# A change to a kernel

A Trainium2 kernel in raw Bass. Each change is traced through the code before it is run; then its result is given, and at the end why.

## The reference

~~~python
import numpy as np
import jax
import jax.numpy as jnp
def _softmax(x, axis=-1):
    return jax.nn.softmax(x, axis=axis)
def _gelu(x):
    return jax.nn.gelu(x, approximate=True)
def _silu(x):
    return jax.nn.silu(x)
def _sigmoid(x):
    return jax.nn.sigmoid(x)
def _layernorm(x, axis=-1, eps=1e-05):
    m = jnp.mean(x, axis=axis, keepdims=True)
    v = jnp.var(x, axis=axis, keepdims=True)
    return (x - m) / jnp.sqrt(v + eps)
def _scatter_add(tgt, idx, src, axis=0):
    return tgt.at[idx].add(src)
def _segment_sum(src, seg, n):
    return jax.ops.segment_sum(src, seg, n)
kernel_name = 'mk_adaln_ffn_d1_seqx_r4_291817'
def setup_inputs(seed: int=0):
    np.random.seed(seed)
    _w = jnp.asarray
    def _rec_inputs():
        import jax
        import jax.numpy as jnp
        _rk = jax.random.key(seed)
        x = 7.22e-05 + 1 * jax.random.normal(jax.random.fold_in(_rk, 1), (2, 1024, 256), jnp.float32)
        _lenS = 1024 - jax.random.randint(jax.random.fold_in(_rk, 7), (2,), 0, max(1, 1024 // 4) + 1, jnp.int32)
        _lenS2 = 1024 - jax.random.randint(jax.random.fold_in(_rk, 8), (2,), 0, max(1, 1024 // 4) + 1, jnp.int32)
        cond_8 = jax.random.uniform(jax.random.fold_in(_rk, 11), (2, 8), jnp.float32, 0.0, 0.999837)
        return (x, cond_8)
    x, cond_8 = _rec_inputs()
    def _L0_cond_setup():
        import jax, jax.numpy as jnp
        import numpy as np
        key = jax.random.key(seed)
        k1, k2, k3, k4, k5 = jax.random.split(key, 5)
        B, N, T, O, G = (32, 64, 256, 256, 8)
        x = jax.random.normal(k1, (B, N, T), dtype=jnp.float32)
        y = jax.random.uniform(k2, (B, G), dtype=jnp.float32)
        weight = jax.random.normal(k3, (G, O, T), dtype=jnp.float32) * (1.0 / np.sqrt(T))
        mask = jax.random.uniform(k4, (O, T), dtype=jnp.float32)
        bias = jax.random.normal(k5, (O,), dtype=jnp.float32)
        return {'x': x, 'y': y, 'weight': weight, 'mask': mask, 'bias': bias}
    _L0_cond_all = _L0_cond_setup()
    _L0_cond_in = {k: v for k, v in _L0_cond_all.items() if k in ('weight', 'mask', 'bias')}
    del _L0_cond_all
    def _L0_ffn_setup():
        import jax, jax.numpy as jnp
        import numpy as np
        B, S, D, H, E = (4, 512, 256, 1024, 8)
        key = jax.random.key(seed)
        ks = jax.random.split(key, 8)
        s_d = 1.0 / np.sqrt(D)
        s_h = 1.0 / np.sqrt(H)
        return {'x': jax.random.normal(ks[0], (B, S, D), dtype=jnp.float32), 'gate_w': jax.random.uniform(ks[1], (E, D), jnp.float32, -s_d, s_d), 'gate_b': jax.random.uniform(ks[2], (E,), jnp.float32, -s_d, s_d), 'w1': jax.random.uniform(ks[3], (E, H, D), jnp.float32, -s_d, s_d), 'b1': jax.random.uniform(ks[4], (E, H), jnp.float32, -s_d, s_d), 'w2': jax.random.uniform(ks[5], (E, D, H), jnp.float32, -s_h, s_h), 'b2': jax.random.uniform(ks[6], (E, D), jnp.float32, -s_h, s_h)}
    _L0_ffn_all = _L0_ffn_setup()
    _L0_ffn_in = {k: v for k, v in _L0_ffn_all.items() if k in ('gate_w', 'gate_b', 'w1', 'b1', 'w2', 'b2')}
    del _L0_ffn_all
    return {'x': x, 'cond_8': cond_8, 'L0_cond_weight': _L0_cond_in['weight'], 'L0_cond_mask': _L0_cond_in['mask'], 'L0_cond_bias': _L0_cond_in['bias'], 'L0_ffn_gate_w': _L0_ffn_in['gate_w'], 'L0_ffn_gate_b': _L0_ffn_in['gate_b'], 'L0_ffn_w1': _L0_ffn_in['w1'], 'L0_ffn_b1': _L0_ffn_in['b1'], 'L0_ffn_w2': _L0_ffn_in['w2'], 'L0_ffn_b2': _L0_ffn_in['b2']}
def reference(x, cond_8, L0_cond_weight, L0_cond_mask, L0_cond_bias, L0_ffn_gate_w, L0_ffn_gate_b, L0_ffn_w1, L0_ffn_b1, L0_ffn_w2, L0_ffn_b2):
    import jax
    import jax.numpy as jnp
    def _L0_cond_ref(x, y, weight, mask, bias):
        import jax, jax.numpy as jnp
        import numpy as np
        masked_w = weight * mask[None, :, :]
        w_bot = jnp.einsum('bg,got->bot', y, masked_w)
        return jnp.einsum('bnt,bot->bno', x, w_bot) + bias
    def _L0_ffn_ref(x, gate_w, gate_b, w1, b1, w2, b2):
        import jax, jax.numpy as jnp
        import numpy as np
        B, S, D, H, E = (4, 512, 256, 1024, 8)
        b, s, d = x.shape
        xf = x.reshape(-1, d)
        logits = xf @ gate_w.T + gate_b
        top1 = jnp.argmax(logits, axis=-1)
        out = jnp.zeros_like(xf)
        n_experts = w1.shape[0]
        for e in range(n_experts):
            h = jax.nn.relu(xf @ w1[e].T + b1[e])
            y = h @ w2[e].T + b2[e]
            out = out + jnp.where((top1 == e)[:, None], y, jnp.zeros((), y.dtype))
        return out.reshape(b, s, d)
    x = x + _L0_ffn_ref(_L0_cond_ref(x, cond_8, L0_cond_weight, L0_cond_mask, L0_cond_bias), L0_ffn_gate_w, L0_ffn_gate_b, L0_ffn_w1, L0_ffn_b1, L0_ffn_w2, L0_ffn_b2)
    return x
_drawn_inputs = setup_inputs
def setup_inputs(seed=0):
    import zlib
    import numpy as np
    out = dict(_drawn_inputs(seed))
    spreads = {}
    factors = {'L0_ffn_b1': 4.216, 'L0_ffn_b2': 3.278}
    for name, (base, spread) in spreads.items():
        noise = np.random.default_rng([zlib.crc32(name.encode()), seed]).standard_normal(out[name].shape)
        drawn = base * np.exp(spread * noise) if base else spread * noise
        out[name] = jnp.asarray(drawn.astype(out[name].dtype))
    for name, factor in factors.items():
        out[name] = (out[name] * factor).astype(out[name].dtype)
    return out
~~~

## The kernel

This version passes the check below. Parts that the changes do not touch are left out, as marked.

~~~python
from contextlib import ExitStack
import concourse.bass as bass
from concourse import mybir
ALU = mybir.AluOpType
ACT = mybir.ActivationFunctionType
AX = mybir.AxisListType
F32 = mybir.dt.float32
F16 = mybir.dt.float16
BF16 = mybir.dt.bfloat16
I32 = mybir.dt.int32
P = 128
B, S, D = 2, 1024, 256
E, H, G = 8, 1024, 8
TOK = B * S
TT = TOK // P
TPB = S // P
KD = D // P
KH = H // P
SLOT_TILES = TOK // P + E - 1
ST = SLOT_TILES + 1
NT = SLOT_TILES + 3
CW = KD * D
CH = 1024
CPL = D * H // P // CH
CPE = 2 * CPL
CHUNKS = E * CPE
AHEAD = 4
POOL_SPLITS = 3
LOADED = 2 * CPE
EARLY = 7
PER_TILE = 2
WSCALE = 64.0
RING = 6
GATHERED = 4
HALF = KH * P // 2
SURE = TOK // P
LOOPS = (SURE - 2) // RING
AFTER = 2 + LOOPS * RING
STORES = ((0, 6), (6, 11), (11, 14), (14, 16))
assert POOL_SPLITS == EARLY - AHEAD
X16_PLACE = LOADED + AHEAD
EP = 32
CG = P // EP
FIRST_STORES = 2
XC = S // CG
def build(nc, x_t, x_rows, cond_y, cond_w, cond_mask, cond_bias, gate_t, gate_b, w_all, b1, b2, out):
    both_rows = nc.dram_tensor("both_rows", [TOK, 2 * D], F32, kind="Internal").ap()
    with ExitStack() as ctx:
        def sb(name, shape, dt=F32):
            return ctx.enter_context(nc.sbuf_tensor(name, shape, dt))
        def sem(name):
            return ctx.enter_context(nc.semaphore(name))
        wsp = sb("wsp", [P, (CHUNKS + AHEAD) * 2 * CH], F16)
        def place32(n):
            return wsp[:, bass.ds(n * 2 * CH, 2 * CH)].bitcast(F32)
        def hi_of(n):
            return wsp[:, bass.ds(n * 2 * CH, CH)]
        def lo_of(n):
            return wsp[:, bass.ds(n * 2 * CH + CH, CH)]
        at = (CHUNKS + AHEAD - 2 * CPE) * 2 * CH
        condw = wsp[:, at:at + CPE * 2 * CH].bitcast(F32).rearrange("p (g n) -> p g n", g=G)
        at += CPE * 2 * CH
        xT = wsp[:, at:at + CPE * 2 * CH].bitcast(F32).rearrange("p (k n) -> p k n", k=KD)
        x16 = wsp[:, X16_PLACE * 2 * CH:(X16_PLACE + 4) * 2 * CH].rearrange("p (a k n) -> p a k n", a=2, k=KD)
        stage = sb("stage", [P, TT * D + 5 * CW])
        xf = stage[:, 0:TT * D].rearrange("p (t n) -> p t n", n=D)
        at = TT * D
        wbot = stage[:, at:at + 2 * CW].rearrange("p (b k n) -> p b k n", b=B, k=KD)
        oh_slot = stage[:, at:at + TT * P // 2].bitcast(BF16).rearrange("p (t n) -> p t n", t=TT)
        at += 2 * CW
        w_t = stage[:, at:at + 2 * CW].bitcast(F16).rearrange("p (b a n) -> p b a n", b=B, a=2)
        at += 2 * CW
        mask = stage[:, at:at + CW]
        w1s = stage[:, 0:2 * CPL * CH].bitcast(F16).rearrange("p (b n) -> p b n", b=2)
        hT = sb("hT", [P, 2, 2, KH * P], F16)
        products = hT[:, :, :, :].rearrange("p b a n -> p (b a n)").bitcast(F32).rearrange("p (r n) -> p r n", n=CW)
        tables = hT[:, :, :, :].rearrange("p b a n -> p (b a n)").bitcast(F32)
        taken = [0]
        def table(words):
            taken[0] += words
            assert taken[0] <= 2 * KH * P
            return tables[:, taken[0] - words:taken[0]]
        logits_t = table(B * XC)
        pick = table(TT * E).rearrange("p (t e) -> p t e", e=E)
        per_tile = table(E * TT)
        upto = table(E * TT).rearrange("p (e t) -> p e t", e=E)
        place = table(E * TT).rearrange("p (e t) -> p e t", e=E)
        sel = table(TT * ST).rearrange("p (t n) -> p t n", n=ST)
        tok_rhs = table(TT * ST).bitcast(BF16).rearrange("p (t n) -> p t n", n=2 * ST)
        past = table(NT * E).rearrange("p (t e) -> p t e", e=E)
        b2_all = sb("b2_all", [P, E, D])
        y_all = sb("y_all", [P, B * G])
# ... lines 93 to 100 left out
        before = sb("before", [P, P], BF16)
# ... lines 102 to 104 left out
        tile_no = sb("tile_no", [P, ST])
        tile_at = sb("tile_at", [P, NT])
        usual_goal = sb("usual_goal", [P, NT])
        tok_tile = sb("tok_tile", [P, TT])
        part_no = sb("part_no", [P, 1])
# ... lines 110 to 123 left out
        tok_of_slot = sb("tok_of_slot", [P, ST], I32)
        tile_e = sb("tile_e", [P, NT])
        goal_f = sb("goal_f", [P, 2, NT])
        same = sb("same", [P, NT])
        packed = sb("packed", [P, 4, ST])
        tile_expert = sb("tile_expert", [P, ST], I32)
        tile_plan = sb("tile_plan", [P, ST], I32)
        tiles_used = sb("tiles_used", [P, 2], I32)
        rows_in = sb("rows_in", [P, RING, 2 * D])
        xg, res = rows_in[:, :, 0:D], rows_in[:, :, D:2 * D]
        xs = sb("xs", [P, 2, 2, D], F16)
        psum = ctx.enter_context(nc.psum_tensor("psum", [P, 8, 512], F32))
        ps_prefix = psum[:, 0, 0:E * TT]
# ... lines 137 to 148 left out
        ld_x = [sem(f"ld_x{n}") for n in range(B)]
        ld_chunk = [sem(f"ld_chunk{n}") for n in range(CPE)]
        landed = sem("landed")
        consts = sem("consts")
# ... lines 153 to 177 left out
        lo_pool = sem("lo_pool")
        lo_late = sem("lo_late")
        oh_ready = sem("oh_ready")
        rank_ps = sem("rank_ps")
        dve_step = sem("dve_step")
        tok_rhs_ready = sem("tok_rhs_ready")
        tok_ps = sem("tok_ps")
        experts_known = sem("experts_known")
        routed = sem("routed")
        x_in = [sem(f"x_in{n}") for n in range(RING)]
        x_stored = sem("x_stored")
        stored = [sem(f"stored{n}") for n in range(RING)]
        xT_ps = sem("xT_ps")
        xhi_ready = sem("xhi_ready")
        xlo_ready = sem("xlo_ready")
        w1_ready = sem("w1_ready")
        h_ps = sem("h_ps")
        hhi_ready = sem("hhi_ready")
        hlo_ready = sem("hlo_ready")
        y_ps = sem("y_ps")
        y_ready = sem("y_ready")
        N_CONST = 11
        RANKS_AFTER = 3
        HIGH_AFTER = (7, 12)
        def quarter(q):
            return slice(q * TOK // 4, (q + 1) * TOK // 4)
        def late(i, n):
            return not isinstance(i, int) or i >= n
        class Plan:
            def __init__(self, eng, i):
                word = eng.value_load(tile_plan[0:1, bass.ds(i + 1, 1)], min_val=0, max_val=(1 << 18) - 1)
                self.expert, self.next_expert = word & 7, (word >> 3) & 7
                self.goal, self.next_goal = (word >> 6) & 31, (word >> 11) & 31
                self.same, self.next_same = (word >> 16) & 1, (word >> 17) & 1
        def following_plan(eng, i, plan):
            return None if isinstance(i, int) and i == SLOT_TILES - 1 else Plan(eng, i + 1)
        def split_chunks(eng, split, done, goal):
            more = goal - done
            with eng.If(more > 0):
                with eng.Fori(0, more) as m:
                    split(nc.s_assert_within(done + m, 0, CHUNKS - EARLY - 1, skip_runtime_bounds_check_because=
                                             "done + m < goal, which is at most CHUNKS - EARLY"))
            with eng.Else():
                eng.nop()
        def if_used(eng, used, i, work):
            if not isinstance(i, int) or i < SURE:
                work()
            elif i < SLOT_TILES:
                with eng.If(used > i):
                    work()
                with eng.Else():
                    eng.nop()
        def load_used(eng):
            return eng.value_load(tiles_used[0:1, 1:2], min_val=SURE, max_val=SLOT_TILES)
        def slot_tiles(eng, tile, plans=True):
            plan = tile(0, 0, 0, 1, plans and Plan(eng, 0))
            tile(1, 1, 1, 1, plan)
            with eng.Fori(0, LOOPS) as j:
                plan = plans and Plan(eng, RING * j + 2)
                for u in range(RING):
                    plan = tile(RING * j + 2 + u, u % 2, (2 + u) % RING, j + 1 + (2 + u) // RING, plan)
            plan = plans and Plan(eng, AFTER)
            for i in range(AFTER, SLOT_TILES):
                plan = tile(i, i % 2, i % RING, i // RING + 1, plan)
        block = ctx.enter_context(nc.Block())
        @block.sync
        def _(sp):
# ... lines 245 to 251 left out
            def load_chunk(e, q):
                src = w_all[bass.ds(e, 1), :, q * CH:(q + 1) * CH].rearrange("o p n -> (o p) n")
                sp.dma_start(place32(e * CPE + q + AHEAD), src).then_inc(ld_chunk[q], 16)
            def confirm(q, turn):
                sp.wait_ge(ld_chunk[q], 16 * turn)
                sp.sem_inc(landed, 1)
            def store_rows(n):
                t, end = STORES[n]
                sp.wait_ge(rows_ready, end)
                sp.dma_start(both_rows[t * P:end * P, 0:D].rearrange("(t p) d -> p t d", p=P),
                             xf[:, t:end, :]).then_inc(rows_stored[n], 16)
            for q in range(CPE):
                load_chunk(0, q)
            for e in range(1, LOADED // CPE):
                for q in range(CPE):
                    confirm(q, e)
                    load_chunk(e, q)
            for n in range(len(STORES)):
                store_rows(n)
            for q in range(CPE):
                confirm(q, LOADED // CPE)
            sp.wait_ge(x_in[1], 16)
            sp.wait_ge(wbot0_ready, 1)
            sp.wait_ge(wbot1_ready, 1)
            sp.wait_ge(rows_ps, TT)
            for n in range(len(STORES)):
                sp.wait_ge(rows_stored[n], 16)
            load_chunk(LOADED // CPE, 0)
            load_chunk(LOADED // CPE, 1)
            sp.dma_start(b2_all[:, :, :], b2.partition_broadcast(P)).then_inc(ld_b2, 16)
            with sp.Fori(LOADED // CPE, E - 1) as e:
                for q in range(CPE):
                    confirm(q, e + 1)
                    load_chunk(e + (q + 2) // CPE, (q + 2) % CPE)
            for q in range(CPE):
                confirm(q, E)
                if q + 2 < CPE:
                    load_chunk(E - 1, q + 2)
        @block.gpsimd
        def _(pool):
# ... lines 292 to 299 left out
            for n in range(1, 4):
                pool.wait_ge(product_ready, n + 1)
                g.tensor_tensor(acc, products[:, 0, :] if n == 1 else acc, products[:, n, :], ALU.add).then_inc(cond_sum, 1)
                pool.wait_ge(cond_sum, n)
            g.affine_select(out=before[:, :], in_=ones_h[:, :], compare_op=ALU.is_gt, fill=0.0, base=0,
                            pattern=[[1, P]], channel_multiplier=-1).then_inc(consts, 1)
            def iota(t, pattern, base=0, cm=0):
                g.iota(t, pattern, base=base, channel_multiplier=cm,
                       allow_small_or_imprecise_dtypes=True).then_inc(consts, 1)
# ... lines 309 to 314 left out
            iota(usual_goal[:, :], [[PER_TILE, NT]], base=-2 * PER_TILE)
            g.memset(same[:, :], 0.0).then_inc(consts, 1)
            g.memset(rows_in[:, :, :], 0.0).then_inc(pool_step, 1)
            for q in (0, 1, 3):
# ... lines 319 to 322 left out
            for n in range(POOL_SPLITS):
                pool.wait_ge(hi_ready, n + 1)
                raw = place32(n + AHEAD)
                g.tensor_scalar(raw, raw, WSCALE, 1.0, ALU.mult, ALU.mult).then_inc(raw_scaled, 1)
                pool.wait_ge(raw_scaled, n + 1)
                g.tensor_tensor(lo_of(n), raw, hi_of(n), ALU.subtract).then_inc(lo_pool, 1)
            def token(i):
                return bass.IndirectOffsetOnAxis(ap=tok_of_slot[:, i:i + 1], axis=0)
            def gather(i):
                if i >= RING:
                    pool.wait_ge(stored[i % RING], 16 * (i // RING))
                g.indirect_dma_start(rows_in[:, i % RING, :], None, both_rows, token(i),
                                     bounds_check=TOK - 1, oob_is_err=False).then_inc(x_in[i % RING], 16)
            def scatter(i):
                pool.wait_ge(y_ready, i + 1)
                g.indirect_dma_start(out, token(i), res[:, i % RING, :], None,
                                     bounds_check=TOK - 1, oob_is_err=False).then_inc(stored[i % RING], 16)
            pool.wait_ge(pool_step, 3)
            for n in range(len(STORES)):
# ... lines 342 to 346 left out
            pool.wait_ge(experts_known, 1)
            used = load_used(pool)
            for i in range(SLOT_TILES):
                if_used(pool, used, i + GATHERED, lambda: gather(i + GATHERED))
                if_used(pool, used, i, lambda: scatter(i))
            for i in range(SURE - RING, SLOT_TILES):
                if_used(pool, used, i, lambda: pool.wait_ge(stored[i % RING], 16 * (i // RING + 1)))
        @block.scalar
        def _(act):
# ... lines 356 to 366 left out
            def x_high(q):
                act.wait_ge(ld_x[q // 2], 16)
                part = quarter(q)
                a.copy(x16[:, 0, :, part], xT[:, :, part]).then_inc(x16_hi_ready, 1)
            def w_t_out(b):
                act.wait_ge(wT_ps, b + 1)
                a.mul(w_t[:, b, 0, :], ps_wT[b], WSCALE).then_inc(wT_ready, 1)
            def high(n):
                act.wait_ge(landed, n + 1)
                if n >= AHEAD:
                    act.wait_ge(lo_pool, n - AHEAD + 1)
                a.mul(hi_of(n), place32(n + AHEAD), WSCALE).then_inc(hi_ready, 1)
            act.wait_ge(gate_ps, 1)
            a.copy(gate_w[:, 0, :], ps_gate[0]).then_inc(gate_w_ready, 1)
# ... lines 381 to 398 left out
            def high_late(m):
                act.wait_ge(landed, m + EARLY + 1)
                act.wait_ge(lo_late, m + 1)
                a.mul(hi_of(m + EARLY), place32(m + EARLY + AHEAD), WSCALE).then_inc(hi_ready, 1)
            for n in range(B + len(HIGH_AFTER), EARLY):
                high(n)
            act.wait_ge(experts_known, 1)
            def x_hi(i, b):
                act.wait_ge(xT_ps, i + 1)
                if late(i, 2):
                    act.wait_ge(h_ps, 2 * i - 2)
                for k in range(KD):
                    last = a.activation(xs[:, b, 0, k * P:(k + 1) * P], ps_xT[b][:, k * P:(k + 1) * P], ACT.Identity,
                                        bias=bias_col[:, k:k + 1])
                last.then_inc(xhi_ready, 1)
            def seed_h(i, b, e):
                if late(i, 2):
                    act.wait_ge(hlo_ready, 2 * i - 2)
                a.mul(psum[:, 1 + 2 * b:3 + 2 * b, :].rearrange("p q (c n) -> p (q c) n", n=P),
                      b1_col[:, bass.ds(e * KH, KH)].unsqueeze(2).to_broadcast([P, KH, P]), WSCALE).then_inc(h_seeded, 1)
            def seed_y(i, b, e):
                if late(i, 2):
                    act.wait_ge(y_ready, i - 1)
                a.mul(ps_y[b], b2_all[:, bass.ds(e, 1), :].rearrange("p a n -> p (a n)"),
                      WSCALE * WSCALE).then_inc(y_seeded, 1)
            def h_hi(i, b):
                if late(i, 2):
                    act.wait_ge(y_ps, i - 1)
                for q in range(2):
                    act.wait_ge(h_ps, 2 * i + q + 1)
                    a.activation(hT[:, b, 0, q * HALF:(q + 1) * HALF], ps_h[b][q], ACT.Relu).then_inc(hhi_ready, 1)
            used = load_used(act)
            plan = Plan(act, -1)
            act.wait_ge(ld_b1, 16)
            act.wait_ge(primed, 1)
            seed_h(0, 0, plan.next_expert)
            x_hi(0, 0)
            split_chunks(act, high_late, 0, plan.goal)
            split_chunks(act, high_late, plan.goal, plan.next_goal)
            def tile(i, b, r, turn, plan):
                if_used(act, used, i + 1, lambda: x_hi(i + 1, 1 - b))
                if_used(act, used, i + 2, lambda: split_chunks(act, high_late, plan.goal, plan.next_goal))
                next_plan = following_plan(act, i, plan)
                if_used(act, used, i + 1, lambda: seed_h(i + 1, 1 - b, plan.next_expert))
                if_used(act, used, i, lambda: h_hi(i, b))
                if not late(i, 1):
                    act.wait_ge(ld_b2, 16)
                if_used(act, used, i, lambda: seed_y(i, b, plan.expert))
                return next_plan
            slot_tiles(act, tile)
        @block.vector
        def _(dve):
            v = nc.vector
            step = [0]
            def then(ins):
                ins.then_inc(dve_step, 1)
                step[0] += 1
                dve.wait_ge(dve_step, step[0])
            dve.wait_ge(ld_y, 16)
            acc = wbot[:, 0, :, :].rearrange("p k n -> p (k n)")
            for n in range(G):
                if n % 2 == 0:
                    dve.wait_ge(ld_cw[n // 2], 16)
                if n == 0:
                    then(v.tensor_scalar(acc, condw[:, 0, :], y_all[:, 0:1], None, ALU.mult))
                else:
                    then(v.scalar_tensor_tensor(acc, condw[:, n, :], y_all[:, n:n + 1], acc, ALU.mult, ALU.add))
            dve.wait_ge(ld_mask, 16)
# ... lines 467 to 472 left out
            def logits_t_out(b):
                dve.wait_ge(logits_t_ps, b + 1)
                v.tensor_scalar(logits_t[:, b * XC:(b + 1) * XC], ps_logits_t[b], logit_bias[:, 0:1], None,
                                ALU.add).then_inc(logits_t_ready, 1)
            def x_low(q):
                dve.wait_ge(x16_hi_ready, q + 1)
                part = quarter(q)
                v.tensor_tensor(x16[:, 1, :, part], xT[:, :, part], x16[:, 0, :, part],
                                ALU.subtract).then_inc(x16_lo_ready[q], 1)
            def w_t_low(b):
                dve.wait_ge(wT_ready, b + 1)
                v.scalar_tensor_tensor(w_t[:, b, 1, :], ps_wT[b], WSCALE, w_t[:, b, 0, :],
                                       ALU.mult, ALU.subtract).then_inc(wT_lo_ready, 1)
# ... lines 486 to 493 left out
            def low(n):
                dve.wait_ge(hi_ready, n + 1)
                v.scalar_tensor_tensor(lo_of(n), place32(n + AHEAD), WSCALE, hi_of(n),
                                       ALU.mult, ALU.subtract).then_inc(lo_late, 1)
            def low_late(m):
                dve.wait_ge(hi_ready, m + EARLY + 1)
                v.scalar_tensor_tensor(lo_of(m + EARLY), place32(m + EARLY + AHEAD), WSCALE, hi_of(m + EARLY),
                                       ALU.mult, ALU.subtract).then_inc(lo_late, 1)
            def over_e(t):
                return t.unsqueeze(2).to_broadcast([P, TT, E])
# ... lines 504 to 507 left out
            then(v.tensor_reduce(best[:, :], logits, AX.X, ALU.max))
            then(v.tensor_tensor(pick[:, :, :], logits, over_e(best[:, :]), ALU.is_equal))
            then(v.tensor_tensor(pick[:, :, :], pick[:, :, :], e_bc, ALU.mult))
            then(v.tensor_reduce(first[:, :], pick[:, :, :], AX.X, ALU.min))
            v.tensor_tensor(oh[:, :, :].rearrange("p e t -> p t e"), e_bc, over_e(first[:, :]),
                            ALU.is_equal).then_inc(oh_ready, 1)
            dve.wait_ge(rank_ps, 1)
            then(v.tensor_copy(per_tile[:, :], ps_count))
# ... lines 516 to 536 left out
            then(v.tensor_tensor(sel[:, :, :], tile_no[:, :].unsqueeze(1).to_broadcast([P, TT, ST]),
                                 slot_hi[:, :].unsqueeze(2).to_broadcast([P, TT, ST]), ALU.is_equal))
            v.tensor_scalar(tok_rhs[:, :, 0:ST], sel[:, :, :], part_no[:, 0:1], None, ALU.mult)
            v.tensor_tensor(tok_rhs[:, :, ST:2 * ST], sel[:, :, :],
                            tok_tile[:, :].unsqueeze(2).to_broadcast([P, TT, ST]), ALU.mult).then_inc(tok_rhs_ready, 1)
            for t in range(TT):
                v.tensor_scalar(oh_slot[:, t, :], iota_r[:, :], slot_lo[:, t:t + 1], None, ALU.is_equal).then_inc(tok_rhs_ready, 1)
            dve.wait_ge(tok_ps, 1)
            then(v.tensor_copy(tok_f[:, :], ps_tok))
            then(v.scalar_tensor_tensor(tok_sum[:, :], tok_f[:, ST:2 * ST], float(P), tok_f[:, 0:ST], ALU.mult, ALU.add))
            v.tensor_scalar(tok_of_slot[:, :], tok_sum[:, :], float(TOK), None, ALU.add).then_inc(routed, 1)
            then(v.tensor_tensor(past[:, :, :], ends[:, :].unsqueeze(1).to_broadcast([P, NT, E]),
                                 tile_at[:, :].unsqueeze(2).to_broadcast([P, NT, E]), ALU.is_le))
            then(v.tensor_reduce(tile_e[:, :], past[:, :, :], AX.X, ALU.add))
            then(v.tensor_scalar(tile_e[:, :], tile_e[:, :], float(E - 1), None, ALU.min))
            v.tensor_copy(tile_expert[:, :], tile_e[:, 1:1 + ST])
            then(v.tensor_scalar(goal_f[:, 0, :], tile_e[:, :], float(CPE), float(CPE - EARLY), ALU.mult, ALU.add))
            then(v.tensor_tensor(goal_f[:, 0, :], goal_f[:, 0, :], usual_goal[:, :], ALU.max))
            then(v.tensor_scalar(goal_f[:, 1, :], goal_f[:, 0, :], float(CHUNKS - EARLY), 0.0, ALU.min, ALU.max))
            v.tensor_tensor(same[:, 2:NT], tile_e[:, 2:NT], tile_e[:, 0:NT - 2], ALU.is_equal)
            then(v.tensor_scalar(tiles_used[:, 0:1], ends[:, E - 1:E], 1.0, None, ALU.mult))
            v.tensor_scalar(tiles_used[:, 1:2], tiles_used[:, 0:1], 7, None, ALU.logical_shift_right)
            v.scalar_tensor_tensor(packed[:, 0, :], tile_e[:, 1:1 + ST], 8.0, tile_e[:, 0:ST], ALU.mult, ALU.add)
            then(v.scalar_tensor_tensor(packed[:, 1, :], goal_f[:, 1, 2:2 + ST], 32.0, goal_f[:, 1, 1:1 + ST], ALU.mult, ALU.add))
            v.scalar_tensor_tensor(packed[:, 2, :], packed[:, 1, :], 64.0, packed[:, 0, :], ALU.mult, ALU.add)
            then(v.scalar_tensor_tensor(packed[:, 3, :], same[:, 1:1 + ST], 2.0, same[:, 0:ST], ALU.mult, ALU.add))
            then(v.scalar_tensor_tensor(tile_plan[:, :], packed[:, 3, :], 65536.0, packed[:, 2, :], ALU.mult, ALU.add))
            v.nop().then_inc(experts_known, 1)
            dve.wait_ge(experts_known, 1)
            dve.wait_ge(lo_pool, POOL_SPLITS)
            dve.wait_ge(tok_ps, 1)
            def w1_into(b, expert):
                v.tensor_copy(w1s[:, b, :], wsp[:, bass.ds(expert * (CPE * 2 * CH), CPL * 2 * CH)]).then_inc(w1_ready, 1)
            def w1_copy(i, b, plan):
                dve.wait_ge(lo_late, plan.goal + AHEAD)
                if late(i, 2):
                    dve.wait_ge(h_ps, 2 * i - 2)
                    with dve.If(plan.next_same == 0):
                        w1_into(b, plan.next_expert)
                    with dve.Else():
                        dve.wait_ge(w1_ready, i)
                        dve.nop().then_inc(w1_ready, 1)
                else:
                    w1_into(b, plan.next_expert)
            def x_lo(i, b):
                dve.wait_ge(xhi_ready, i + 1)
                for k in range(KD):
                    last = v.scalar_tensor_tensor(xs[:, b, 1, k * P:(k + 1) * P], ps_xT[b][:, k * P:(k + 1) * P],
                                                  bias_col[:, k:k + 1], xs[:, b, 0, k * P:(k + 1) * P],
                                                  ALU.add, ALU.subtract)
                last.then_inc(xlo_ready, 1)
            def h_lo(i, b):
                for q in range(2):
                    dve.wait_ge(hhi_ready, 2 * i + q + 1)
                    v.scalar_tensor_tensor(hT[:, b, 1, q * HALF:(q + 1) * HALF], ps_h[b][q], 0.0,
                                           hT[:, b, 0, q * HALF:(q + 1) * HALF], ALU.max, ALU.subtract).then_inc(hlo_ready, 1)
            def y_out(i, b, r):
                dve.wait_ge(y_ps, i + 1)
                v.scalar_tensor_tensor(res[:, r, :], ps_y[b], 1.0 / (WSCALE * WSCALE), res[:, r, :],
                                       ALU.mult, ALU.add).then_inc(y_ready, 1)
            used = load_used(dve)
            plan = Plan(dve, -1)
            for n in range(FIRST_STORES):
                dve.wait_ge(rows_stored[n], 16)
            with dve.If(plan.next_expert == 0):
                w1_into(0, 0)
            with dve.Else():
                dve.nop()
            low(POOL_SPLITS)
            low(POOL_SPLITS + 1)
            x_lo(0, 0)
            for n in range(POOL_SPLITS + 2, EARLY):
                low(n)
            for n in range(FIRST_STORES, len(STORES)):
                dve.wait_ge(rows_stored[n], 16)
            split_chunks(dve, low_late, 0, plan.goal)
            with dve.If(plan.next_expert > 0):
                w1_copy(0, 0, plan)
            with dve.Else():
                dve.nop()
            split_chunks(dve, low_late, plan.goal, plan.next_goal)
            def tile(i, b, r, turn, plan):
                if_used(dve, used, i + 1, lambda: w1_copy(i + 1, 1 - b, plan))
                if_used(dve, used, i + 1, lambda: x_lo(i + 1, 1 - b))
                if late(i, 2):
                    if_used(dve, used, i - 2, lambda: y_out(i - 2, b, (r - 2) % RING))
                if_used(dve, used, i + 2, lambda: split_chunks(dve, low_late, plan.goal, plan.next_goal))
                next_plan = following_plan(dve, i, plan)
                if_used(dve, used, i, lambda: h_lo(i, b))
                return next_plan
            slot_tiles(dve, tile)
            for i in (SLOT_TILES - 2, SLOT_TILES - 1):
                if_used(dve, used, i, lambda: y_out(i, i % 2, i % RING))
        @block.tensor
        def _(pe):
            t_ = nc.tensor
            def turn_w(b):
                pe.wait_ge([wbot0_ready, wbot1_ready][b], 1)
                for kt in range(KD):
                    for ko in range(KD):
                        last = t_.transpose(ps_wT[b][:, kt * D + ko * P:kt * D + ko * P + P],
                                            wbot[:, b, ko, kt * P:kt * P + P], ident[:, :])
                last.then_inc(wT_ps, 1)
            def fold_gate(b):
                for kt in range(KD):
                    for ko in range(KD):
                        last = t_.matmul(ps_gate[b][:, kt * EP:(kt + 1) * EP], wbot[:, b, ko, kt * P:kt * P + P],
                                         gate[:, ko, 0:EP], start=(ko == 0), stop=(ko == KD - 1))
                last.then_inc(gate_ps, 1)
            def rows(t):
                b = t // TPB
# ... lines 648 to 654 left out
                for k in range(KD):
                    for xp, wp in ((0, 0), (0, 1), (1, 0)):
                        last = t_.matmul(ps_rows[t % 4], x16[:, xp, k, t * P:(t + 1) * P],
                                         w_t[:, b, wp, k * D:(k + 1) * D], start=(k + xp + wp == 0),
                                         stop=(k == KD - 1 and xp == 1))
                last.then_inc(rows_ps, 1)
            def gate_logits(b):
                pe.wait_ge(ld_x[b], 16)
                pe.wait_ge(gate_w_ready, b + 1)
                tokens = xT[:, :, b * S:(b + 1) * S].rearrange("p k (h j n) -> p k j h n", j=CG, n=P)
                for k in range(KD):
                    for j in range(CG):
                        last = t_.matmul(ps_logits_t[b][j * EP:(j + 1) * EP, :], gate_w[:, b, k * EP:(k + 1) * EP],
                                         tokens[:, k, j, :, :], start=(k == 0), stop=(k == KD - 1))
                last.then_inc(logits_t_ps, 1)
            def turn_logits(b):
                pe.wait_ge(logits_t_ready, b + 1)
                for h in range(XC // P):
                    n = b * XC + h * P
                    last = t_.transpose(ps_logits[:, n:n + P], logits_t[:, n:n + P], ident[:, :])
                return last
            def keep_clock_up(n):
                for _ in range(n):
                    t_.matmul(psum[:, 6, :], ones_h[:, :], ones_h[:, :].unsqueeze(1).to_broadcast([P, 4, P]),
                              start=True, stop=True)
            pe.wait_ge(consts, 2)
# ... lines 681 to 686 left out
            for ko in range(KD):
                last = t_.matmul(ps_gate_bias, gate[:, ko, :], bias_col[:, ko:ko + 1], start=(ko == 0), stop=(ko == KD - 1))
            last.then_inc(gate_bias_ps, 1)
            gate_logits(0)
            pe.wait_ge(wbot1_ready, 1)
# ... lines 692 to 701 left out
            oh_f = oh[:, :, :].rearrange("p e t -> p (e t)")
            t_.matmul(ps_prefix, before[:, :], oh_f, start=True, stop=True)
            t_.matmul(ps_count, ones_h[:, :], oh_f, start=True, stop=True).then_inc(rank_ps, 1)
            for t in range(RANKS_AFTER, TT):
                rows(t)
            for t in range(TT):
                pe.wait_ge(tok_rhs_ready, t + 2)
                last = t_.matmul(ps_tok, oh_slot[:, t, :], tok_rhs[:, t, :], start=(t == 0), stop=(t == TT - 1))
            last.then_inc(tok_ps, 1)
            pe.wait_ge(routed, 1)
            pe.wait_ge(rows_ready, TT)
            keep_clock_up(20)
            for bank in range(1, 7):
                last = t_.matmul(psum[:, bank, :], ones_h[:, :], ones_h[:, :].unsqueeze(1).to_broadcast([P, 4, P]),
                                 start=True, stop=True)
            last.then_inc(primed, 1)
            pe.wait_ge(experts_known, 1)
            def turn_x(i, b, r, turn):
                pe.wait_ge(x_in[r], 16 * turn)
                if late(i, 2):
                    pe.wait_ge(xlo_ready, i - 1)
                for k in range(KD):
                    last = t_.transpose(ps_xT[b][:, k * P:(k + 1) * P], xg[:, r, k * P:(k + 1) * P], ident[:, :])
                last.then_inc(xT_ps, 1)
            def layer1(i, b):
                pe.wait_ge(w1_ready, i + 1)
                pe.wait_ge(xlo_ready, i + 1)
                pe.wait_ge(h_seeded, i + 1)
                for c in range(KH):
                    o = ps_h[b][c // 4][:, (c % 4) * P:(c % 4 + 1) * P]
                    for k in range(KD):
                        for wp, xp in ((0, 0), (0, 1), (1, 0)):
                            w = k * 2 * CH + wp * CH + c * P
                            last = t_.matmul(o, w1s[:, b, w:w + P], xs[:, b, xp, k * P:(k + 1) * P],
                                             start=False, stop=(c % 4 == 3 and k == KD - 1 and wp == 1),
                                             skip_group_check=True)
                    if c % 4 == 3:
                        last.then_inc(h_ps, 1)
            def layer2(i, b):
                e = pe.value_load(tile_expert[0:1, bass.ds(i, 1)], min_val=0, max_val=E - 1)
                pe.wait_ge(y_seeded, i + 1)
                for c in range(KH):
                    if c % 4 == 0:
                        pe.wait_ge(hlo_ready, 2 * i + c // 4 + 1)
                    chunk = CPL + c * D // CH
                    high = wsp[:, bass.ds(e * (CPE * 2 * CH) + chunk * 2 * CH + c * D % CH, D)]
                    low = wsp[:, bass.ds(e * (CPE * 2 * CH) + chunk * 2 * CH + CH + c * D % CH, D)]
                    for hp, w in ((0, high), (1, high), (0, low)):
                        last = t_.matmul(ps_y[b], hT[:, b, hp, c * P:(c + 1) * P], w,
                                         start=False, stop=(c == KH - 1 and w is low), skip_group_check=True)
                last.then_inc(y_ps, 1)
            used = load_used(pe)
            turn_x(0, 0, 0, 1)
            def tile(i, b, r, turn, plan=None):
                if_used(pe, used, i + 1, lambda: turn_x(i + 1, 1 - b, (r + 1) % RING, turn + (1 if r == RING - 1 else 0)))
                if_used(pe, used, i, lambda: layer1(i, b))
                if late(i, 1):
                    if_used(pe, used, i - 1, lambda: layer2(i - 1, 1 - b))
            slot_tiles(pe, tile, plans=False)
            i = SLOT_TILES - 1
            if_used(pe, used, i, lambda: layer2(i, i % 2))
def kernel(x, cond_8, L0_cond_weight, L0_cond_mask, L0_cond_bias, L0_ffn_gate_w, L0_ffn_gate_b,
           L0_ffn_w1, L0_ffn_b1, L0_ffn_w2, L0_ffn_b2):
    import numpy as np
    import concourse.bacc as bacc
    from concourse.bass_utils import run_bass_kernel_spmd
    def c(a):
        return np.ascontiguousarray(a)
    def padded_gate(a):
        return np.tile(np.pad(a, ((0, 0), (0, EP - E))), (1, CG))
    x, y, cw, cm, cb, gw, gb, w1, b1, w2, b2 = map(np.asarray, (
# ... lines 773 to 791 left out
    args = [nc.dram_tensor(n, a.shape, mybir.dt.from_np(a.dtype), kind="ExternalInput").ap() for n, a in arrays.items()]
    out = nc.dram_tensor("out", (TOK, D), F32, kind="ExternalOutput").ap()
# ... lines 794 to 797 left out
~~~

## The check

Each version is built for the chip and then run in the instruction-level simulator with its race detector on. The run must end, and the outputs must be finite and agree with the reference within bounds. A version can fail by a data race, a semaphore race, a deadlock, NaN or inf, wrong values, a read of memory that it has not written, or a refusal by the build. The simulator fills memory that was never written with NaN and refuses most reads of bytes that still belong to an earlier tile.

## Change 1, to the kernel above

~~~diff
--- before.py
+++ after.py
@@ -31,6 +31,7 @@
 PER_TILE = 2
 WSCALE = 64.0
 RING = 6
+W1_BUFS = 3
 GATHERED = 4
 HALF = KH * P // 2
 SURE = TOK // P
@@ -71,7 +72,7 @@
         w_t = stage[:, at:at + 2 * CW].bitcast(F16).rearrange("p (b a n) -> p b a n", b=B, a=2)
         at += 2 * CW
         mask = stage[:, at:at + CW]
-        w1s = stage[:, 0:2 * CPL * CH].bitcast(F16).rearrange("p (b n) -> p b n", b=2)
+        w1s = stage[:, 0:W1_BUFS * CPL * CH].bitcast(F16).rearrange("p (b n) -> p b n", b=W1_BUFS)
         hT = sb("hT", [P, 2, 2, KH * P], F16)
         products = hT[:, :, :, :].rearrange("p b a n -> p (b a n)").bitcast(F32).rearrange("p (r n) -> p r n", n=CW)
         tables = hT[:, :, :, :].rearrange("p b a n -> p (b a n)").bitcast(F32)
@@ -191,6 +192,7 @@
         xhi_ready = sem("xhi_ready")
         xlo_ready = sem("xlo_ready")
         w1_ready = sem("w1_ready")
+        w1_in = [sem(f"w1_in{n}") for n in range(W1_BUFS)]
         h_ps = sem("h_ps")
         hhi_ready = sem("hhi_ready")
         hlo_ready = sem("hlo_ready")
@@ -427,6 +429,15 @@
                 for q in range(2):
                     act.wait_ge(h_ps, 2 * i + q + 1)
                     a.activation(hT[:, b, 0, q * HALF:(q + 1) * HALF], ps_h[b][q], ACT.Relu).then_inc(hhi_ready, 1)
+            def w1_load(i, r, turn, plan):
+                act.wait_ge(lo_late, plan.goal + AHEAD)
+                if late(i, W1_BUFS):
+                    act.wait_ge(h_ps, 2 * i - 4)
+                with act.If(plan.next_same == 0):
+                    act.dma_start(w1s[:, r % W1_BUFS, :],
+                                  wsp[:, bass.ds(plan.next_expert * (CPE * 2 * CH), CPL * 2 * CH)]).then_inc(w1_in[r % W1_BUFS], 16)
+                with act.Else():
+                    act.sem_inc(w1_in[r % W1_BUFS], 16)
             used = load_used(act)
             plan = Plan(act, -1)
             act.wait_ge(ld_b1, 16)
@@ -441,6 +452,7 @@
                 next_plan = following_plan(act, i, plan)
                 if_used(act, used, i + 1, lambda: seed_h(i + 1, 1 - b, plan.next_expert))
                 if_used(act, used, i, lambda: h_hi(i, b))
+                if_used(act, used, i + 2, lambda: w1_load(i + 2, (r + 2) % RING, turn + (1 if r >= RING - 2 else 0), next_plan))
                 if not late(i, 1):
                     act.wait_ge(ld_b2, 16)
                 if_used(act, used, i, lambda: seed_y(i, b, plan.expert))
@@ -553,7 +565,7 @@
             then(v.tensor_scalar(goal_f[:, 0, :], tile_e[:, :], float(CPE), float(CPE - EARLY), ALU.mult, ALU.add))
             then(v.tensor_tensor(goal_f[:, 0, :], goal_f[:, 0, :], usual_goal[:, :], ALU.max))
             then(v.tensor_scalar(goal_f[:, 1, :], goal_f[:, 0, :], float(CHUNKS - EARLY), 0.0, ALU.min, ALU.max))
-            v.tensor_tensor(same[:, 2:NT], tile_e[:, 2:NT], tile_e[:, 0:NT - 2], ALU.is_equal)
+            v.tensor_tensor(same[:, W1_BUFS:NT], tile_e[:, W1_BUFS:NT], tile_e[:, 0:NT - W1_BUFS], ALU.is_equal)
             then(v.tensor_scalar(tiles_used[:, 0:1], ends[:, E - 1:E], 1.0, None, ALU.mult))
             v.tensor_scalar(tiles_used[:, 1:2], tiles_used[:, 0:1], 7, None, ALU.logical_shift_right)
             v.scalar_tensor_tensor(packed[:, 0, :], tile_e[:, 1:1 + ST], 8.0, tile_e[:, 0:ST], ALU.mult, ALU.add)
@@ -567,17 +579,9 @@
             dve.wait_ge(tok_ps, 1)
             def w1_into(b, expert):
                 v.tensor_copy(w1s[:, b, :], wsp[:, bass.ds(expert * (CPE * 2 * CH), CPL * 2 * CH)]).then_inc(w1_ready, 1)
-            def w1_copy(i, b, plan):
+            def w1_copy(b, plan):
                 dve.wait_ge(lo_late, plan.goal + AHEAD)
-                if late(i, 2):
-                    dve.wait_ge(h_ps, 2 * i - 2)
-                    with dve.If(plan.next_same == 0):
-                        w1_into(b, plan.next_expert)
-                    with dve.Else():
-                        dve.wait_ge(w1_ready, i)
-                        dve.nop().then_inc(w1_ready, 1)
-                else:
-                    w1_into(b, plan.next_expert)
+                w1_into(b, plan.next_expert)
             def x_lo(i, b):
                 dve.wait_ge(xhi_ready, i + 1)
                 for k in range(KD):
@@ -611,12 +615,13 @@
                 dve.wait_ge(rows_stored[n], 16)
             split_chunks(dve, low_late, 0, plan.goal)
             with dve.If(plan.next_expert > 0):
-                w1_copy(0, 0, plan)
+                w1_copy(0, plan)
             with dve.Else():
                 dve.nop()
             split_chunks(dve, low_late, plan.goal, plan.next_goal)
             def tile(i, b, r, turn, plan):
-                if_used(dve, used, i + 1, lambda: w1_copy(i + 1, 1 - b, plan))
+                if not late(i, 1):
+                    w1_copy(1, plan)
                 if_used(dve, used, i + 1, lambda: x_lo(i + 1, 1 - b))
                 if late(i, 2):
                     if_used(dve, used, i - 2, lambda: y_out(i - 2, b, (r - 2) % RING))
@@ -723,8 +728,11 @@
                 for k in range(KD):
                     last = t_.transpose(ps_xT[b][:, k * P:(k + 1) * P], xg[:, r, k * P:(k + 1) * P], ident[:, :])
                 last.then_inc(xT_ps, 1)
-            def layer1(i, b):
-                pe.wait_ge(w1_ready, i + 1)
+            def layer1(i, b, r, turn):
+                if late(i, 2):
+                    pe.wait_ge(w1_in[r % W1_BUFS], 32 * turn - (32 if r < 2 else 16 if r < 5 else 0))
+                else:
+                    pe.wait_ge(w1_ready, i + 1)
                 pe.wait_ge(xlo_ready, i + 1)
                 pe.wait_ge(h_seeded, i + 1)
                 for c in range(KH):
@@ -732,7 +740,7 @@
                     for k in range(KD):
                         for wp, xp in ((0, 0), (0, 1), (1, 0)):
                             w = k * 2 * CH + wp * CH + c * P
-                            last = t_.matmul(o, w1s[:, b, w:w + P], xs[:, b, xp, k * P:(k + 1) * P],
+                            last = t_.matmul(o, w1s[:, r % W1_BUFS, w:w + P], xs[:, b, xp, k * P:(k + 1) * P],
                                              start=False, stop=(c % 4 == 3 and k == KD - 1 and wp == 1),
                                              skip_group_check=True)
                     if c % 4 == 3:
@@ -754,7 +762,7 @@
             turn_x(0, 0, 0, 1)
             def tile(i, b, r, turn, plan=None):
                 if_used(pe, used, i + 1, lambda: turn_x(i + 1, 1 - b, (r + 1) % RING, turn + (1 if r == RING - 1 else 0)))
-                if_used(pe, used, i, lambda: layer1(i, b))
+                if_used(pe, used, i, lambda: layer1(i, b, r, turn))
                 if late(i, 1):
                     if_used(pe, used, i - 1, lambda: layer2(i - 1, 1 - b))
             slot_tiles(pe, tile, plans=False)
~~~

### Trace

1. The diff, hunk by hunk.
- `W1_BUFS = 3`: new constant.
- `w1s` grows from two to three buffers inside `stage`.
- `w1_in[0..2]`: three new semaphores.
- `w1_load` on ScalarE: waits on `lo_late` and `h_ps`, then either a DMA from `wsp` to `w1s[:, r % 3, :]` with +16, or `sem_inc` of 16.
- The ScalarE `tile` calls `w1_load(i + 2, ..., next_plan)` after `h_hi`.
- `same` now compares tiles three apart and is written from column 3.
- `w1_copy` loses the `h_ps` wait, the `If` and the `w1_ready` wait and nop.
- The VectorE `tile` copies only for i = 0, into buffer 1.
- `layer1` waits on `w1_in` from tile 2 on and reads buffer `r % 3`.

2. Constants and space. CW = 512, CPL = 2, CPE = 4, TT = 16, SLOT_TILES = 23, LOOPS = 2, AFTER = 14. `stage` has 4096 + 2560 = 6656 words per partition. Three buffers need 3·2·1024 = 6144 words, so no allocation grows. Each buffer is 2048 words, or 4096 F16, equal to the source length `CPL * 2 * CH` = 4096 F16. The DMA is F16 to F16, SBUF to SBUF, with no cast, which the Activation queue may issue.

3. What lies under buffer 2? Words 4096..6144 hold `wbot` and `oh_slot` (4096..5120) and `w_t` (5120..6144). `mask` starts at 6144 and is untouched. The first write is `w1_load(2)`. Last readers:
- PE reads `wbot` in `turn_w` and `fold_gate`, `w_t` in `rows`, and `oh_slot` in the `ps_tok` matmuls. All precede the matmul that carries `primed`, and the Trainium skill ("PSUM — Partial Sum Buffer") states that matmuls start and complete in program order. ScalarE executes `act.wait_ge(primed, 1)` before the loop.
- VectorE reads `w_t` in `w_t_low`, and its result feeds `rows`; those waits are left out and are not guessed.
- VectorE writes `oh_slot` with `tok_rhs_ready`, and PE waits on it up to t + 2.
The alias is ordered through `primed`.

4. Ring index. In the loop i = 6j + 2 + u and r = (2 + u) % 6 = i % 6, so `r % 3` = i % 3. Tiles 0 and 1 use buffers 0 and 1, as the VectorE copies write them. `w1_ready` now receives exactly two increments, and `layer1` waits for 1 and 2. Loop indices are not ints, so `late(i, 2)` holds there.

5. Counts on `w1_in`. Loads start at tile 2. Buffer 2 gets tiles 2, 5, 8, 11; buffer 0 gets 3, 6, 9; buffer 1 gets 4, 7, 10. With turn = i // 6 + 1:
- tile 2: r = 2, 32 − 16 = 16, first load. Tiles 3 and 4 likewise 16.
- tile 5: r = 5, 32, second load.
- tile 6: r = 0, turn 2, 64 − 32 = 32, second load (3, 6). Tile 7 likewise.
- tile 8: 64 − 16 = 48, third. Tile 11: 64, fourth.
- tile 22: r = 4, turn 4, 112; buffer 1 loads 4, 7, ..., 22 are seven.
Every value matches, so PE does not wait on a count that never comes.

6. Plan fields. `Plan(i)` reads column i + 1: expert = `tile_e[i+1]`, next_expert = `tile_e[i+2]`, next_same = `same[i+2]`, goal = `goal_f[1][i+2]`. Tile t has expert `tile_e[t+1]`. `w1_load(i+2)` uses Plan(i+1): next_expert = `tile_e[i+3]`, the expert of tile i + 2. next_same = `same[i+3]` compares `tile_e[i+3]` with `tile_e[i]`, the expert of tile i − 1, which held that buffer. For loads of tiles 3 and 4 the comparison is with tiles 0 and 1, which VectorE copied. At i = 22 `next_plan` is None, but i + 2 = 24 is not below 23 and no work is traced.

7. The first load. For tile 2, next_same = `same[3]` = (`tile_e[3]` == `tile_e[0]`). Tile 2's expert sits in column 3, and column 0 belongs to a tile "−1" that never loaded anything. The passing code avoided this case: `w1_copy` copied unconditionally when `late(i, 2)` was false. `w1_load` has only `if late(i, W1_BUFS)` around the `h_ps` wait; the `If` on next_same applies to tile 2 too. Is `same[3]` equal to 1? The iota of `tile_at` is left out. From `tile_expert = tile_e[:, 1:1 + ST]`, column 1 is tile 0, so column 0 lies before the first slot. `tile_e` counts experts whose end is at or below `tile_at`; for a position below every end this count is 0. So `same[3]` = 1 exactly when tile 2 belongs to expert 0, meaning expert 0 holds more than 256 tokens (ends padded to 128, slot 256 inside expert 0).

8. How likely is that? 2048 tokens over 8 experts average 256. The logits include `gate_w @ bias` with a unit-normal bias: standard deviation about 16 · 0.036 = 0.58 per expert. The token-dependent part: weight entries 1/16, mask rms 0.58, y norm about 1.6, giving features of deviation about 0.94 and logits of about 0.54. Routing is therefore skewed; some experts take far more than 256 tokens and several far fewer. Expert 0 exceeding 256 is somewhat below even odds, roughly four in ten. If it does, buffer 2 keeps `oh_slot` bits (written over `wbot`) and `w_t` bits. Fp32 low halves read as F16 include NaN patterns, but `oh_slot` overwrote those words with BF16 zeros and ones (finite as F16), and `w_t` is finite F16. The outcome would be finite wrong values for tile 2, and for tile 5 if it were skipped again.

9. Overwrite of a buffer in use. The load for tile t replaces tile t − 3's weights; `layer1(t−3)` ends at `h_ps` = 2(t − 3) + 2 = 2t − 4, the value waited. Closed by that line.

10. Source ready, and deadlock. The wait is `lo_late >= goal + AHEAD` with goal from Plan(i+1), which equals Plan(i).next_goal. VectorE reaches that in `split_chunks` of its `tile(i)`, under the same `used > i + 2`. It needs `hi_ready` from ScalarE's split earlier in `tile(i)`, `x_hi(i+1)` also earlier, and `y_ps` ≥ i − 1, which needs `seed_y(i−2)`, long issued. For i = 0, `w1_copy(1, plan)` waits on a goal already split. No cycle. `lo_late` counts 4 early lows plus late ones; goal ≥ 4e − 3 for e = `tile_e[i+3]`? Plan(i+1).goal = `goal_f[1][i+3]`, built from `tile_e[i+3]`, so chunks below 7 + 4e − 3 = 4e + 4 are split, covering the expert. Later splits write higher places only. Chunks 0..2 come from GpSimd, ordered by `dve.wait_ge(lo_pool, POOL_SPLITS)` ahead of the lows.

11. Semaphore ordering on `w1_in`. From tile 5 on, the increment for tile t follows the `h_ps` wait for 2t − 4, raised by matmuls issued after PE's wait for tile t − 3 on that same semaphore; those for tiles 2, 3 and 4 are the first on theirs. Only one increment per buffer is outstanding, so no two increments can meet one wait. Buffers 0 and 1 overlap `xf`; their first DMA (tile 3) follows `layer1(0)`, and the `lo_late` increments of `low_late` come after all of VectorE's `rows_stored` waits.

12. Buffer 1 copy. `w1_copy(1, plan)` follows all `rows_stored` waits, as before. `same[2]` now stays 0 from the memset and is unused by loads.

13. Weighing. Counts, aliases and waits close. The single fault is the skippable first load of buffer 2, which depends on the data: certain wrong values if expert 0 spans three tiles, harmless otherwise. The printed lines cannot fix the routing counts. The estimate of step 8 puts the harmless case slightly ahead. The riskiest other access is the DMA over `w_t` and `oh_slot`, closed by `act.wait_ge(primed, 1)`. The forecast is a pass by a thin margin, with wrong values as the alternative.

Verdict before the run: it passes the check (chance of passing: 50 in 100).

### Result

The version gave wrong values.

~~~text
output 0 (2, 1024, 256): relative error 1.473e-01 (under 2e-2 is asked for); farthest at (1, 228, 28): -2.327329158782959 for 0.15384608507156372
~~~

## Trying a fix

Step 7 found this fault. The relative error of 1.473e-01, farthest at (1, 228, 28), fits `same[3]` letting tile 2 skip the first fill of buffer 2. A repair must leave column 3 at the memset's zero; the line that writes `same` is the one to mend.

~~~diff
--- before.py
+++ after.py
@@ -566,5 +566,5 @@
             then(v.tensor_tensor(goal_f[:, 0, :], goal_f[:, 0, :], usual_goal[:, :], ALU.max))
             then(v.tensor_scalar(goal_f[:, 1, :], goal_f[:, 0, :], float(CHUNKS - EARLY), 0.0, ALU.min, ALU.max))
-            v.tensor_tensor(same[:, W1_BUFS:NT], tile_e[:, W1_BUFS:NT], tile_e[:, 0:NT - W1_BUFS], ALU.is_equal)
+            v.tensor_tensor(same[:, W1_BUFS + 1:NT], tile_e[:, W1_BUFS + 1:NT], tile_e[:, 1:NT - W1_BUFS], ALU.is_equal)
             then(v.tensor_scalar(tiles_used[:, 0:1], ends[:, E - 1:E], 1.0, None, ALU.mult))
             v.tensor_scalar(tiles_used[:, 1:2], tiles_used[:, 0:1], 7, None, ALU.logical_shift_right)
~~~

Column 3 keeps the memset's 0.0, so tile 2 always takes the DMA branch, while column 4 still compares tile 3 with tile 0. Both sources and the output have NT - 4 columns, and both branches add 16, so no count moves. The new risk is the first DMA over `wbot`, `oh_slot` and `w_t`, which the skip may have hidden; `primed` orders it behind the TensorE reads. A pass is likely. Chance of passing: 91 in 100.

The patched version passed the check.

The run bears out the repair in the simulator; it was not run on a chip. It cures the fault: tile 2 now always loads buffer 2. The line that fills `tile_at` is left out, so step 7 inferred what column 0 holds; the patch changes column 3 alone, and its pass shows that `same[3]` was 1 in the failing run. Only that one skip is given up, and it was never valid; later loads may still be skipped. "A repair must leave column 3 at the memset's zero" is too strong: `w1_load` could also issue its DMA without the flag when `late(i, W1_BUFS)` is false.

## Why change 1 failed

The rule comes from the code: a load may be skipped only if the buffer already holds that expert's weights, put there for an earlier tile and not overwritten since. Before the change, `same[2]` made an equally empty comparison, but `w1_copy` ignored the flag and copied unconditionally when `late(i, 2)` was false. That branch protected the first fills. A chip would use the same stale bytes (not run).

The trace in hindsight. Step 7 found the cause, and step 8 named the outcome: "finite wrong values for tile 2". Step 13 then discounted it: "The estimate of step 8 puts the harmless case slightly ahead." That rested on "roughly four in ten", a guess at expert 0's token count. Step 8's deviations (0.58, 0.94, 0.54) recount correctly, but they give the spread among experts, not one seed's count. The threshold of 256 is the mean load, 2048 / 8, so the estimate could not separate the two cases.

Step 7 had also seen that the unconditional early copy has no counterpart in `w1_load`. A removed guard whose loss ordinary inputs reach at near-even odds should have led the forecast. The counts of steps 5, 6, 9 and 10 hold on recount.

To carry over. When a change deepens a buffer ring whose loads are skipped by a "same as N tiles ago" flag, evaluate the flag for the first fill of each buffer, whichever engine makes it, and check that it cannot read as a match there or that it is bypassed. If ordinary inputs can set it, treat that as the expected failure.
